# A change to a kernel

A Trainium2 kernel in raw Bass. Each change is traced through the code before it is run; then its result is given, and at the end why.

## The kernel

This version passes the check below. Parts that the changes do not touch are left out, as marked.

~~~python
from contextlib import ExitStack
import concourse.bass as bass
from concourse import mybir
ALU = mybir.AluOpType
ACT = mybir.ActivationFunctionType
AX = mybir.AxisListType
F32 = mybir.dt.float32
F32R = mybir.dt.float32r
F16 = mybir.dt.float16
BF16 = mybir.dt.bfloat16
P = 128
EPS = 1e-5
HEADS = 16
LAG = 3
DMA = 16
def at_least(eng, sem, value):
    if isinstance(value, int) and value <= 0:
        return
    eng.wait_ge(sem, value)
def xattn_ffn(nc, x, ctx, norm_g, norm_b, tnorm_g, tnorm_b, Wq, bq, Wk, bk, Wv, bv,
              U1, V1, b1, U2, V2, b2, out):
    B, T, D = x.shape
    N, L = ctx.shape[1], ctx.shape[2]
    HD = D // HEADS
    RANK, F = V1.shape
    assert D == 512 and RANK == P and HD == 32
    DC, LC, FC = D // P, L // P, F // P
    TB = 512
    TT = TB // P
    BLOCKS = B * T // TB
    PER_B = T // TB
    G = HEADS // 4
    J = 4
    KS = 3 * HD + 2
    VW = HD + 1
    HALF = HEADS // 2
    SCALE = float(HD) ** -0.5
    xf = x.rearrange("b t d -> (b t) d")
    of = out.rearrange("b t d -> (b t) d")
    with ExitStack() as stack:
        def sb(name, shape, dt=F32):
            return stack.enter_context(nc.sbuf_tensor(name, shape, dt))
        def psum(name):
            return stack.enter_context(nc.psum_tensor(name, [P, 512], F32))
        def sem(name):
            return stack.enter_context(nc.semaphore(name))
        wq = sb("wq", [P, 2, DC, D], F32R)
        u1 = sb("u1", [P, 2, DC, RANK], F32R)
        v1 = sb("v1", [P, 2, F], F32R)
        u2 = sb("u2", [P, 2, FC, RANK], F32R)
        v2 = sb("v2", [P, 2, D], F32R)
        bqs = sb("bqs", [P, DC])
        b1s = sb("b1s", [P, FC])
        q_bias = sb("q_bias", [P, DC])
# ... lines 55 to 69 stand in the diff
        kbd = sb("kbd", [P, G, J * N], F32R)
        vs = sb("vs", [N, HEADS, 3, VW], BF16)
        st1 = sb("st1", [P, TT, 6])
        mv1 = sb("mv1", [P, TT, 2])
        ln1 = sb("ln1", [P, 6, TT])
        st2 = ytmp[:, 0, 0:TT * 6].rearrange("p (t s) -> p t s", t=TT)
        mv2 = sb("mv2", [P, TT, 2])
        ln2 = sb("ln2", [P, 4, TT])
        rinv = sb("rinv", [P, 2, 2, HALF])
        mneg = ytmp[:, 1, 0:TT * HEADS].rearrange("p (t h) -> p t h", t=TT)
        msp = ytmp[:, 1, TT * HEADS:3 * TT * HEADS].rearrange("p (t h) -> p t h", t=TT)
        mrow = ytmp[0:2 * HEADS, 0, :]
        pair = [psum(f"pair{i}") for i in range(2)]
        sc = [psum(f"sc{i}") for i in range(2)]
        dv = [psum(f"dv{i}") for i in range(4)]
        k_dram = nc.dram_tensor("k_dram", (2, P, G, B, N), F32, kind="Internal").ap()
        v_dram = nc.dram_tensor("v_dram", (B, N, HEADS * 3 * VW), BF16, kind="Internal").ap()
# ... lines 87 to 96 left out
        u1_raw = stage(DC, RANK, P)
        u2_raw = stage(FC, RANK, P)
        v1_raw = x1[:, :, :].rearrange("p t d -> p (t d)")
        qflat = ql[:, :, :].rearrange("p g t -> p (g t)")
# ... lines 101 to 111 stand in the diff
        ks_in = sem("ks_in"); kbd_in = sem("kbd_in"); vs_in = sem("vs_in")
        q_in = sem("q_in"); m_in = sem("m_in")
        consts = sem("consts"); cleared = sem("cleared"); const_step = sem("const_step")
        setup_pe = sem("setup_pe"); setup_dve = sem("setup_dve"); setup_step = sem("setup_step")
# ... lines 116 to 133 stand in the diff
        Q_DMAS, K_DMAS, KBD_DMAS = 3 * J, 3 * J, J
        class Turn:
            def __init__(self, k, has_next=True, has_x=True):
                self.k, self.has_next, self.has_x = k, has_next, has_x
                if has_next:
                    p0 = PROLOGUE_PAIR + 14 * k
                    self.q, self.t2, self.pu1, self.pu2, self.t1 = p0, p0 + 4, p0 + 8, p0 + 9, p0 + 10
# ... lines 141 to 149 stand in the diff
        last = Turn(BLOCKS - 1, has_next=False, has_x=False)
        def run(eng, body):
            body(first)
# ... lines 153 to 156 left out
        T1_FIRST, Q_FIRST, T1_SECOND = 0, 4, 8
        block = stack.enter_context(nc.Block())
        @block.sync
        def _(sp):
            def tokens(ap, j):
                return ap[bass.ds(j * TB, TB), :].rearrange("(t p) d -> p t d", p=P)
# ... lines 163 to 173 left out
            def stack_q():
                for row, part in ((0, qh), (HD, ql), (2 * HD, qh)):
                    for j in range(J):
                        sp.dma_start(qs[row:row + HD, j].bitcast(F32),
                                     part[HD * j:HD * (j + 1)].bitcast(F32)).then_inc(q_in, DMA)
            def stack_max():
                for part in range(2):
# ... lines 181 to 187 stand in the diff
                sp.dma_start(dst, src).then_inc(vec_in, DMA)
            sp.dma_start(wq_raw, Wq.rearrange("(c p) n -> p c n", p=P)).then_inc(wq_in, DMA)
# ... lines 190 to 196 stand in the diff
            sp.dma_start(v1_raw, V1).then_inc(v1_in, DMA)
            for g in range(G):
# ... lines 199 to 246 stand in the diff
            def three(o, w, m, first_pass, last_pass, names=None):
                pe.matmul(o, w(0), m(0), start=first_pass, stop=False)
                pe.matmul(o, w(0), m(1), start=False, stop=False)
                return pe.matmul(o, w(1), m(0), start=False, stop=last_pass)
            def pair_bank(use, u):
                at_least(pe, pair_lo, use - 1)
                return pair[u % 2]
            def dv_bank(use, u):
# ... lines 255 to 261 stand in the diff
                    bank = pair_bank(use + c, c)
# ... lines 263 to 277 stand in the diff
                pe.matmul(bank[:, 0:J * N], qh[:, g, P * tt:P * (tt + 1)], kbd[:, g, :],
                          start=True, stop=True).then_inc(dv_full, 1)
            def turn_max(use, blk):
                pe.wait_ge(m_lo, blk + 1)
                at_least(pe, dv_free, use - 3)
# ... lines 283 to 297 stand in the diff
                for b in range(B):
                    mm = pe.transpose(dv[c][:, N * b:N * (b + 1)], c_nrm[:, b, P * c:P * (c + 1)], ident[0:N, 0:N])
                mm.then_inc(setup_pe, 1)
            pe.wait_ge(wq_in, DMA)
            pe.wait_ge(vec_in, DMA * 7)
            for g in range(G):
                for c in range(DC):
                    mm = pe.matmul(dv[3][:, g:g + 1], wq_raw[:, c, P * g:P * (g + 1)], nb[:, c:c + 1],
                                   start=(c == 0), stop=(c == DC - 1))
            mm.then_inc(setup_pe, 1)
            pe.wait_ge(wkv_in, DMA * 2)
            pe.wait_ge(setup_dve, LC)
            for g in range(G):
                for c in range(LC):
# ... lines 312 to 329 stand in the diff
            for s in range(TT * G):
                max_pass(0, s)
            pe.wait_ge(norm1, TT * 2)
            turn_x(T1_SECOND)
# ... lines 334 to 347 stand in the diff
                        bank = dv_bank(t.pv + u, u)
                        if t is not first and u == 0:
                            pe.wait_ge(vs_in, DMA * k)
                        for hh in range(HALF):
                            h = HALF * half + hh
                            if tt == 0:
                                pe.wait_ge(pl_odd if h % 2 else pl_even, HALF * k + h // 2 + 1)
                            o = bank[:, VW * hh:VW * (hh + 1)]
                            w = [pw[0:N, i, TB * h + P * tt:TB * h + P * (tt + 1)] for i in range(2)]
                            terms = [(0, 0), (0, 1), (0, 2), (1, 0), (1, 1)]
# ... lines 358 to 371 stand in the diff
                    pe.wait_ge(pair_hi, t.q + G)
                    pe.wait_ge(kbd_in, DMA * KBD_DMAS * (k + 2))
                for s in range(FC + LAG):
                    if s < FC:
                        bank = sc_bank(t.v1 + s, s)
                        three(bank[:], lambda i: v1[:, i, P * s:P * (s + 1)], lambda i: mid[:, i, :],
                              True, True).then_inc(sc_full, 1)
                        if t.has_next:
                            max_pass(t.sa, s)
                    if s >= LAG:
                        f = s - LAG
# ... lines 383 to 404 stand in the diff
                act.wait_ge(pair_full, use + 1)
                if bias is None:
                    act.activation(o, pair[u % 2][:], ACT.Copy).then_inc(pair_hi, 1)
                else:
                    act.activation(o, pair[u % 2][:], ACT.Identity, bias=bias).then_inc(pair_hi, 1)
# ... lines 410 to 417 left out
            act.wait_ge(setup_dve, LC + 1)
            for g in range(G):
                high(Q_FIRST + g, g, qh[:, g, :], q_bias[:, g:g + 1])
            for c in range(DC):
# ... lines 422 to 456 stand in the diff
                        high(t.t1 + c, c, xt[:, 0, c, :])
            run(act, body)
        @block.vector
        def _(dve):
            def low(use, u, o, hi, bias=None):
                dve.wait_ge(pair_hi, use + 1)
                if bias is None:
                    dve.tensor_tensor(o, pair[u % 2][:], hi.bitcast(F32), ALU.subtract).then_inc(pair_lo, 1)
                else:
                    dve.scalar_tensor_tensor(out=o, in0=pair[u % 2][:], scalar=bias, in1=hi.bitcast(F32),
                                             op0=ALU.add, op1=ALU.subtract).then_inc(pair_lo, 1)
            def stats(src, st, mv, part, done, n):
                for tt in range(TT):
                    ins = dve.bn_stats(st[:, tt, :], src[:, tt, :])
                ins.then_inc(part, 1)
                dve.wait_ge(part, n + 1)
                dve.nop().then_inc(dve_waited, 1)
                for tt in range(TT):
                    ins = dve.bn_aggr(mv[:, tt, :], st[:, tt, :])
                ins.then_inc(done, 1)
# ... lines 477 to 482 left out
            def split_max(blk, use):
                dve.wait_ge(dv_free, use)
                hi, lo = msp[:, :, 0:HEADS], msp[:, :, HEADS:2 * HEADS]
                dve.tensor_copy(hi.bitcast(F32R), mneg).then_inc(m_hi, 1)
                dve.wait_ge(m_hi, blk + 1)
                dve.tensor_tensor(lo.bitcast(F32R), mneg, hi, ALU.subtract).then_inc(m_lo, 1)
# ... lines 489 to 499 stand in the diff
            ins.then_inc(ctx_stats, 1)
            dve.wait_ge(ctx_stats, 1)
            for b in range(B):
                ins = dve.bn_aggr(mv2[0:N, b, :], st2[0:N, b, :])
            ins.then_inc(ctx_stats, 1)
            dve.wait_ge(ctx_coef, 2)
            for b in range(B):
                ins = dve.tensor_scalar(c_nrm[:, b, :], c_raw[:, b, :], mv2[0:N, b, 0:1], ln2[0:N, 1, b:b + 1],
# ... lines 508 to 517 left out
            for c in range(DC):
                ins = dve.tensor_scalar(wq[:, 0, c, :], wq_raw[:, c, :], ng[:, c:c + 1], None, ALU.mult)
            ins.then_inc(wq_hi, 1)
            dve.wait_ge(wq_hi, 1)
            for c in range(DC):
                ins = dve.scalar_tensor_tensor(out=wq[:, 1, c, :], in0=wq_raw[:, c, :], scalar=ng[:, c:c + 1],
                                               in1=wq[:, 0, c, :].bitcast(F32), op0=ALU.mult, op1=ALU.subtract)
# ... lines 525 to 540 stand in the diff
                vf = ytmp[0:N, 1, :].rearrange("n (h d) -> n h d", h=HEADS)
                if n:
                    dve.wait_ge(v_saved, DMA * n)
                dve.wait_ge(setup_pe, LC + 1 + G + n + 1)
                dve.tensor_tensor(ytmp[0:N, 1, :], dv[n][0:N, :], bv_all, ALU.add).then_inc(m_red, 1)
                step += 1
                dve.wait_ge(m_red, step)
                for i in range(3):
                    part = vs[:, :, i, 0:HD]
                    dve.tensor_copy(part, vf).then_inc(m_red, 1)
                    step += 1
                    dve.wait_ge(m_red, step)
                    if i < 2:
                        dve.tensor_tensor(vf, vf, part, ALU.subtract).then_inc(m_red, 1)
# ... lines 555 to 567 stand in the diff
            for c in range(DC):
# ... lines 569 to 591 stand in the diff
                        u = 2 * tt + half
                        bank = dv[u % 4][:, 0:HALF * VW].rearrange("p (h w) -> p h w", w=VW)
                        dve.wait_ge(dv_full, t.pv + u + 1)
                        dve.reciprocal(rinv[:, tt % 2, half, :], bank[:, :, HD]).then_inc(rinv_done, 1)
                        dve.wait_ge(rinv_done, 2 * TT * k + u + 1)
                        dve.tensor_tensor(
                            ytmp[:, tt % 2, 256 * half:256 * (half + 1)].rearrange("p (h d) -> p h d", d=HD),
                            bank[:, :, 0:HD],
                            rinv[:, tt % 2, half, :].unsqueeze(2).to_broadcast([P, HALF, HD]),
# ... lines 601 to 622 stand in the diff
                if t.has_next:
                    save_max(k + 1, t.mt)
# ... lines 625 to 635 stand in the diff
                mean, var = mv1[:, :, 0], mv1[:, :, 1]
                s = LN1_STEPS * n
                pool.nop().then_inc(pool_waited, 1)
                pool.tensor_scalar(ln1[:, 0, :], var, EPS, 1.0, ALU.add, ALU.mult).then_inc(ln1_step, 1)
                pool.wait_ge(ln1_step, s + 1)
                pool.tensor_tensor(ln1[:, 1, :], ln1[:, 0, :], mhalf[:], ALU.pow).then_inc(ln1_step, 1)
                pool.wait_ge(ln1_step, s + 2)
                pool.tensor_tensor(ln1[:, 2, :], var, ln1[:, 1, :], ALU.mult).then_inc(ln1_step, 1)
                pool.wait_ge(ln1_step, s + 3)
                pool.tensor_tensor(ln1[:, 3, :], ln1[:, 2, :], ln1[:, 1, :], ALU.mult).then_inc(ln1_step, 1)
                pool.wait_ge(ln1_step, s + 4)
                pool.nop().then_inc(pool_waited, 1)
                pool.tensor_scalar(ln1[:, 0, :], ln1[:, 3, :], EPS, 1.0, ALU.add, ALU.mult).then_inc(ln1_step, 1)
                pool.wait_ge(ln1_step, s + 5)
                pool.tensor_tensor(ln1[:, 2, :], ln1[:, 0, :], mhalf[:], ALU.pow).then_inc(ln1_step, 1)
                pool.wait_ge(ln1_step, s + 6)
                pool.tensor_tensor(ln1[:, 4, :], ln1[:, 1, :], ln1[:, 2, :], ALU.mult).then_inc(ln1_step, 1)
                pool.wait_ge(ln1_step, s + 7)
                pool.tensor_tensor(ln1[:, 3, :], mean, ln1[:, 4, :], ALU.mult).then_inc(ln1_step, 1)
                pool.wait_ge(ln1_step, s + 8)
                pool.nop().then_inc(pool_waited, 1)
                pool.tensor_scalar(ln1[:, 5, :], ln1[:, 3, :], -1.0, 0.0, ALU.mult, ALU.add).then_inc(ln1_step, 1)
# ... lines 658 to 664 stand in the diff
            pool.wait_ge(const_step, 1)
            pool.affine_select(out=ident[:], in_=ident[:], compare_op=ALU.not_equal, fill=1.0, base=0,
# ... lines 667 to 681 left out
            for n, (w, w_raw) in enumerate(((u1, u1_raw), (v2, v2_raw[:, 0, :]), (u2, u2_raw), (v1, v1_raw))):
                pool.wait_ge(w_hi, n + 1)
                pool.tensor_tensor(w[:, 1], w_raw, w[:, 0].bitcast(F32), ALU.subtract).then_inc(w_lo, 1)
                if n == 1:
                    pool.wait_ge(st1_done, 2)
                    coefficients1(1)
                    pool.wait_ge(pair_full, T1_FIRST + DC)
                    for tt in range(TT):
                        normalise(tt)
# ... lines 691 to 705 stand in the diff
                pool.wait_ge(ln2_step, s + 2)
                pool.tensor_tensor(ln2[:, 2, :], mv2[:, :, 0], ln2[:, 1, :], ALU.mult).then_inc(ln2_step, 1)
# ... lines 708 to 728 stand in the diff
        'L0_ffn_U1', 'L0_ffn_V1', 'L0_ffn_b1', 'L0_ffn_U2', 'L0_ffn_V2', 'L0_ffn_b2']
_CHUNKED = {'L0_xattn_norm_g', 'L0_xattn_norm_b', 'L0_xattn_tnorm_g', 'L0_xattn_tnorm_b', 'L0_xattn_bq',
# ... lines 731 to 750 left out
~~~

## The check

Each version is built for the chip and then run in the instruction-level simulator with its race detector on. The run must end, and the outputs must be finite and agree with the reference within bounds. A version can fail by a data race, a semaphore race, a deadlock, NaN or inf, wrong values, a read of memory that it has not written, or a refusal by the build. The simulator fills memory that was never written with NaN and refuses most reads of bytes that still belong to an earlier tile.

## Change 1, to the kernel above

~~~diff
--- before.py
+++ after.py
@@ -55,15 +55,15 @@
         b2_all = sb("b2_all", [P, D])
         ident = sb("ident", [P, P])
         mhalf = sb("mhalf", [P, TT])
-        xa = sb("xa", [P, TT, D])
         x1 = sb("x1", [P, TT, D])
         xn = sb("xn", [P, TT, D])
         ytmp = sb("ytmp", [P, 2, D])
         xt = sb("xt", [P, 2, DC, TB], F32R)
+        x1t = sb("x1t", [P, 2, DC, TB], F32R)
         qh = sb("qh", [P, G, TB], F32R)
         ql = sb("ql", [P, G, TB])
-        qs = sb("qs", [KS, J, G, TB], F32R)
-        pt = sb("pt", [P, 4, TB])
+        qs = sb("qs", [P, J, G, TB], F32R)
+        pt = xn[0:N]
         pw = sb("pw", [P, 2, HEADS * TB], F16)
         mid = sb("mid", [P, 2, TB], F32R)
         ks = sb("ks", [KS, J, G, N], F32R)
@@ -101,11 +101,12 @@
         c_raw = qflat[0:N, 0:B * L].rearrange("p (b l) -> p b l", b=B)
         c_nrm = qflat[0:N, B * L:2 * B * L].rearrange("p (b l) -> p b l", b=B)
         c_t = qflat[:, 2 * B * L:2 * B * L + LC * B * N].rearrange("p (c n) -> p c n", c=LC)
-        kf = pt[:, 0, 0:B * N]
-        k_hl = pt[:, 1, 0:2 * B * N].rearrange("p (i n) -> p i n", i=2)
-        bv_all = pt[0:N, 2, :]
-        ng, nb, tg, tb, bks = (pt[:, 3, 4 * i:4 * i + n] for i, n in enumerate((DC, DC, LC, LC, DC)))
-        xa_in = sem("xa_in"); x1_in = sem("x1_in"); out_done = sem("out_done")
+        vecs = 2 * B * L + LC * B * N
+        ng, nb, tg, tb, bks = (qflat[:, vecs + 4 * i:vecs + 4 * i + n] for i, n in enumerate((DC, DC, LC, LC, DC)))
+        kf = ytmp[:, 0, 0:B * N]
+        k_hl = [qs[:, g, 0:2, 0:B * N] for g in range(G)]
+        bv_all = b2_all[0:N, :]
+        x_in = sem("x_in"); x1_in = sem("x1_in"); out_done = sem("out_done")
         ctx_in = sem("ctx_in"); vec_in = sem("vec_in"); row_in = sem("row_in")
         wq_in = sem("wq_in"); wkv_in = sem("wkv_in"); v1_in = sem("v1_in"); ffn_in = sem("ffn_in")
         k_saved = sem("k_saved"); v_saved = sem("v_saved")
@@ -116,18 +117,18 @@
         ctx_stats = sem("ctx_stats"); ctx_coef = sem("ctx_coef")
         w_hi = sem("w_hi"); w_lo = sem("w_lo"); wq_hi = sem("wq_hi"); wq_lo = sem("wq_lo")
         pair_full = sem("pair_full"); pair_hi = sem("pair_hi"); pair_lo = sem("pair_lo")
-        sc_full = sem("sc_full"); sc_free = sem("sc_free")
+        sc_full = sem("sc_full"); sc_done = sem("sc_done")
         dv_full = sem("dv_full"); dv_free = sem("dv_free")
-        exp_done = sem("exp_done"); ph_done = sem("ph_done")
+        ph_odd = sem("ph_odd")
         pl_even = sem("pl_even"); pl_odd = sem("pl_odd")
         st1_part = sem("st1_part"); st1_done = sem("st1_done"); ln1_step = sem("ln1_step")
         norm1 = sem("norm1")
         rinv_done = sem("rinv_done"); x1_sum = sem("x1_sum")
         st2_part = sem("st2_part"); st2_done = sem("st2_done"); ln2_step = sem("ln2_step")
         norm2 = sem("norm2"); x1_b2 = sem("x1_b2")
-        gelu_done = sem("gelu_done"); h_hi = sem("h_hi"); h_even = sem("h_even"); h_odd = sem("h_odd")
+        h_hi = sem("h_hi"); h_even = sem("h_even"); h_odd = sem("h_odd")
         u2_done = sem("u2_done")
-        m_red = sem("m_red"); m_hi = sem("m_hi"); m_lo = sem("m_lo"); m_row = sem("m_row")
+        m_red = sem("m_red"); m_hi = sem("m_hi"); m_lo = sem("m_lo")
         dve_waited = sem("dve_waited"); pool_waited = sem("pool_waited")
         LN1_STEPS, LN2_STEPS = 9, 4
         PROLOGUE_PAIR, PROLOGUE_DV = 3 * 4, TT * G + TT
@@ -141,9 +142,10 @@
                 else:
                     p0 = PROLOGUE_PAIR + 14 * k - 4
                     self.q, self.t2, self.pu1, self.pu2, self.t1 = None, p0, p0 + 4, p0 + 5, None
-                d0 = PROLOGUE_DV + 32 * k
-                self.pv, self.sa, self.mt = d0, d0 + 8, d0 + 24
-                self.v2 = d0 + 28 if has_next else d0 + 8
+                self.pu2_before = PROLOGUE_PAIR + 14 * (k - 1) + 9
+                d0 = PROLOGUE_DV - TT + 32 * k
+                self.v2, self.pv, self.sa, self.mt = d0, d0 + 4, d0 + 12, d0 + 28
+                self.v2_last = d0 + 12
                 self.sb, self.v1 = 32 * k, 32 * k + 16
         first = Turn(0)
         last_x = Turn(BLOCKS - 2, has_x=False)
@@ -181,7 +183,7 @@
                     sp.dma_start(qs[3 * HD + part:3 * HD + part + 1].bitcast(F32)
                                  .rearrange("p j g t -> p (j g) t"),
                                  mrow[HEADS * part:HEADS * (part + 1), :]).then_inc(m_in, DMA)
-            sp.dma_start(xa[:], tokens(xf, 0)).then_inc(xa_in, DMA)
+            sp.dma_start(xn[:], tokens(xf, 0)).then_inc(x_in, DMA)
             sp.dma_start(c_raw, ctx.rearrange("b n l -> n b l")).then_inc(ctx_in, DMA)
             for dst, src in ((ng, norm_g), (nb, norm_b), (tg, tnorm_g), (tb, tnorm_b), (bqs[:], bq),
                              (bks, bk), (b1s[:], b1)):
@@ -190,7 +192,6 @@
             sp.dma_start(wk_raw, Wk.rearrange("(c p) n -> p c n", p=P)).then_inc(wkv_in, DMA)
             sp.dma_start(wv_raw, Wv.rearrange("(c p) n -> p c n", p=P)).then_inc(wkv_in, DMA)
             sp.dma_start(bv_all, bv.rearrange("(a d) -> a d", a=1).to_broadcast([N, D])).then_inc(row_in, DMA)
-            sp.dma_start(b2_all[:], b2.rearrange("(a d) -> a d", a=1).to_broadcast([P, D])).then_inc(row_in, DMA)
             sp.dma_start(u1_raw, U1.rearrange("(c p) n -> p c n", p=P)).then_inc(ffn_in, DMA)
             sp.dma_start(v2_raw[:, 0, :], V2).then_inc(ffn_in, DMA)
             sp.dma_start(u2_raw, U2.rearrange("(c p) n -> p c n", p=P)).then_inc(ffn_in, DMA)
@@ -199,48 +200,54 @@
                 sp.wait_ge(setup_dve, LC + 1 + g + 1)
                 for part in range(2):
                     sp.dma_start(k_dram[part, :, g].rearrange("p b n -> p (b n)"),
-                                 k_hl[:, part, :]).then_inc(k_saved, DMA)
-            for n, b in enumerate(reversed(range(B))):
-                sp.wait_ge(setup_dve, LC + 1 + G + n + 1)
-                sp.dma_start(v_dram[b], vs[:].rearrange("n h i w -> n (h i w)")).then_inc(v_saved, DMA)
+                                 k_hl[g][:, part, :].bitcast(F32)).then_inc(k_saved, DMA)
+            sp.wait_ge(pair_full, T1_FIRST + DC)
+            sp.dma_start(xn[:], tokens(xf, 1)).then_inc(x_in, DMA)
             sp.wait_ge(k_saved, DMA * 2 * G)
             sp.wait_ge(cleared, 2)
             load_diagonal(0)
             load_keys(0)
-            sp.wait_ge(norm1, TT)
-            sp.dma_start(xa[:], tokens(xf, 1)).then_inc(xa_in, DMA)
             sp.wait_ge(pair_lo, Q_FIRST + G)
             stack_q()
-            sp.wait_ge(m_row, 1)
+            for n, b in enumerate(reversed(range(B))):
+                sp.wait_ge(setup_dve, LC + 1 + G + n + 1)
+                sp.dma_start(v_dram[b], vs[:].rearrange("n h i w -> n (h i w)")).then_inc(v_saved, DMA)
+            sp.dma_start(b2_all[:], b2.rearrange("(a d) -> a d", a=1).to_broadcast([P, D])).then_inc(row_in, DMA)
+            sp.wait_ge(dv_free, PROLOGUE_DV)
             stack_max()
             def body(t):
                 k = t.k
-                if t is first:
-                    sp.wait_ge(w_lo, 4)
-                at_least(sp, out_done, DMA * k)
-                sp.dma_start(x1[:], tokens(xf, k)).then_inc(x1_in, DMA)
                 if t is not first:
-                    sp.wait_ge(dv_full, t.pv)
+                    sp.wait_ge(dv_full, t.v2)
                     sp.dma_start(vs[:].rearrange("n h i w -> n (h i w)"),
                                  v_dram[bass.ds(k // PER_B, 1)].rearrange("b n f -> (b n) f")
                                  ).then_inc(vs_in, DMA)
                 else:
                     sp.wait_ge(v_saved, DMA * B)
-                if t.has_x:
-                    sp.wait_ge(norm1, TT * (k + 2))
-                    sp.dma_start(xa[:], tokens(xf, k + 2)).then_inc(xa_in, DMA)
-                if t.has_next:
-                    sp.wait_ge(dv_full, t.pv)
+                if t.has_next:
+                    sp.wait_ge(dv_full, t.v2)
                     load_diagonal((k + 1) // PER_B)
+                if t is first:
+                    sp.wait_ge(w_lo, 4)
+                else:
+                    sp.wait_ge(dv_free, t.v2 + TT)
+                    sp.dma_start(tokens(of, k - 1), x1[:]).then_inc(out_done, DMA)
+                    sp.wait_ge(out_done, DMA * k)
+                sp.dma_start(x1[:], tokens(xf, k)).then_inc(x1_in, DMA)
+                if t.has_next:
                     sp.wait_ge(sc_full, t.sb + HEADS)
                     load_keys((k + 1) // PER_B)
                     sp.wait_ge(pair_lo, t.q + G)
                     stack_q()
-                    sp.wait_ge(m_row, k + 2)
+                if t.has_x:
+                    sp.wait_ge(pair_full, t.t2 + DC)
+                    sp.dma_start(xn[:], tokens(xf, k + 2)).then_inc(x_in, DMA)
+                if t.has_next:
+                    sp.wait_ge(dv_free, t.mt + TT)
                     stack_max()
-                sp.wait_ge(dv_free, t.v2 + TT)
-                sp.dma_start(tokens(of, k), x1[:]).then_inc(out_done, DMA)
             run(sp, body)
+            sp.wait_ge(dv_free, last.v2_last + TT)
+            sp.dma_start(tokens(of, BLOCKS - 1), x1[:]).then_inc(out_done, DMA)
             sp.wait_ge(out_done, DMA * BLOCKS)
         @block.tensor
         def _(pe):
@@ -255,7 +262,7 @@
                 at_least(pe, dv_free, use - 3)
                 return dv[u % 4]
             def sc_bank(use, u):
-                at_least(pe, sc_free, use - 1)
+                at_least(pe, sc_done, use - 1)
                 return sc[u % 2]
             def turn_x(use):
                 for c in range(DC):
@@ -263,15 +270,15 @@
                     for tt in range(TT):
                         mm = pe.transpose(bank[:, P * tt:P * (tt + 1)], xn[:, tt, P * c:P * (c + 1)], ident[:])
                     mm.then_inc(pair_full, 1)
-            def project_q(use, g, between=None):
-                bank = pair_bank(use + g, g)
-                for c in range(DC):
-                    mm = three(bank[:], lambda i: wq[:, i, c, P * g:P * (g + 1)],
-                               lambda i: xt[:, i, c, :], c == 0, c == DC - 1)
-                    if c == DC - 1:
-                        mm.then_inc(pair_full, 1)
-                    if between:
-                        between(c)
+            def project_q(use, g, c, x_use):
+                if c == 0:
+                    pair_bank(use + g, g)
+                if g == 0:
+                    pe.wait_ge(pair_lo, x_use + c + 1)
+                mm = three(pair[g % 2][:], lambda i: wq[:, i, c, P * g:P * (g + 1)],
+                           lambda i: xt[:, i, c, :], c == 0, c == DC - 1)
+                if c == DC - 1:
+                    mm.then_inc(pair_full, 1)
             def max_pass(use, s):
                 tt, g = divmod(s, G)
                 bank = dv_bank(use + s, s)
@@ -283,15 +290,19 @@
                 for tt in range(TT):
                     mm = pe.transpose(dv[0][0:2 * HEADS, P * tt:P * (tt + 1)], msp[:, tt, :], ident[:])
                 mm.then_inc(dv_full, TT)
-            def scores(t, g, j):
-                h = J * g + j
+            def scores(t, h):
+                g, j = divmod(h, J)
                 bank = sc_bank(t.sb + h, h)
                 if h == 0:
                     pe.wait_ge(q_in, DMA * Q_DMAS * (t.k + 1))
                     pe.wait_ge(m_in, DMA * 2 * (t.k + 1))
                     pe.wait_ge(ks_in, DMA * K_DMAS * (t.k + 1))
-                pe.matmul(bank[0:N, :], ks[:, j, g, :], qs[:, j, g, :],
+                pe.matmul(bank[0:N, :], ks[:, j, g, :], qs[0:KS, j, g, :],
                           start=True, stop=True).then_inc(sc_full, 1)
+            def output_rows(use, tt):
+                bank = dv_bank(use + tt, tt)
+                three(bank[:], lambda i: mid[:, i, P * tt:P * (tt + 1)], lambda i: v2[:, i, :],
+                      True, True).then_inc(dv_full, 1)
             pe.wait_ge(consts, 1)
             pe.wait_ge(setup_step, 1)
             for c in range(LC):
@@ -312,18 +323,18 @@
                     mm = pe.matmul((pair + sc)[g][:, 0:B * N], wk_raw[:, c, P * g:P * (g + 1)], c_t[:, c, :],
                                    start=(c == 0), stop=(c == LC - 1))
                 mm.then_inc(setup_pe, 1)
+            pe.wait_ge(norm1, TT)
+            pe.wait_ge(setup_dve, LC + 1 + 2)
+            turn_x(T1_FIRST)
+            pe.wait_ge(wq_lo, 1)
+            for g in range(G):
+                for c in range(DC):
+                    project_q(Q_FIRST, g, c, T1_FIRST)
             for n, b in enumerate(reversed(range(B))):
                 for c in range(LC):
                     mm = pe.matmul(dv[n][0:N, :], c_t[:, c, N * b:N * (b + 1)], wv_raw[:, c, :],
                                    start=(c == 0), stop=(c == LC - 1))
                 mm.then_inc(setup_pe, 1)
-            pe.wait_ge(norm1, TT)
-            pe.wait_ge(setup_dve, LC + 1 + 2)
-            turn_x(T1_FIRST)
-            pe.wait_ge(pair_lo, T1_FIRST + DC)
-            pe.wait_ge(wq_lo, 1)
-            for g in range(G):
-                project_q(Q_FIRST, g)
             pe.wait_ge(pair_hi, Q_FIRST + G)
             pe.wait_ge(kbd_in, DMA * KBD_DMAS)
             pe.wait_ge(setup_dve, LC + 1 + G + B)
@@ -334,14 +345,17 @@
             turn_max(TT * G, 0)
             def body(t):
                 k = t.k
-                if t.has_next:
-                    pe.wait_ge(pair_lo, t.q)
-                    for g in range(G):
-                        project_q(t.q, g, lambda j: scores(t, g, j))
-                else:
-                    for g in range(G):
-                        for j in range(J):
-                            scores(t, g, j)
+                if t is not first:
+                    pe.wait_ge(pair_lo, t.pu2_before + 1)
+                    output_rows(t.v2, 0)
+                    output_rows(t.v2, 1)
+                for h in range(HEADS):
+                    scores(t, h)
+                    if h < 2:
+                        if t is not first:
+                            output_rows(t.v2, 2 + h)
+                    elif h < 2 + (G - 1) * DC and t.has_next:
+                        project_q(t.q, (h - 2) // DC, (h - 2) % DC, t.q - DC)
                 for tt in range(TT):
                     for half in range(2):
                         u = 2 * tt + half
@@ -358,14 +372,17 @@
                             for n, (i, v) in enumerate(terms):
                                 mm = pe.matmul(o, w[i], vs[:, h, v, :], start=(n == 0), stop=(n == len(terms) - 1))
                         mm.then_inc(dv_full, 1)
+                if t.has_next:
+                    for c in range(DC):
+                        project_q(t.q, G - 1, c, t.q - DC)
                 pe.wait_ge(norm2, TT * (k + 1))
                 turn_x(t.t2)
-                pe.wait_ge(pair_lo, t.t2 + DC)
                 if t is first:
                     pe.wait_ge(w_lo, 4)
                 bank = pair_bank(t.pu1, 0)
                 for c in range(DC):
-                    mm = three(bank[:], lambda i: u1[:, i, c, :], lambda i: xt[:, i, c, :], c == 0, c == DC - 1)
+                    pe.wait_ge(pair_lo, t.t2 + c + 1)
+                    mm = three(bank[:], lambda i: u1[:, i, c, :], lambda i: x1t[:, i, c, :], c == 0, c == DC - 1)
                 mm.then_inc(pair_full, 1)
                 pe.wait_ge(pair_lo, t.pu1 + 1)
                 if t.has_next:
@@ -383,22 +400,18 @@
                         if f == 0:
                             acc = pair_bank(t.pu2, 1)
                         pe.wait_ge(h_odd if f % 2 else h_even, FC // 2 * k + f // 2 + 1)
-                        mm = three(acc[:], lambda i: u2[:, i, f, :], lambda i: xt[:, i, f % 4, :],
+                        mm = three(acc[:], lambda i: u2[:, i, f, :], lambda i: x1t[:, i, f % 4, :],
                                    f == 0, f == FC - 1)
-                        mm.then_inc(u2_done, 1)
-                pe.wait_ge(u2_done, FC * (k + 1))
-                pe.nop().then_inc(pair_full, 1)
+                        mm.then_inc(u2_done if f < FC - 1 else pair_full, 1)
                 if t.has_next:
                     turn_max(t.mt, k + 1)
                 if t.has_x:
                     pe.wait_ge(norm1, TT * (k + 3))
                     turn_x(t.t1)
-                pe.wait_ge(pair_lo, t.pu2 + 1)
-                for tt in range(TT):
-                    bank = dv_bank(t.v2 + tt, tt)
-                    three(bank[:], lambda i: mid[:, i, P * tt:P * (tt + 1)], lambda i: v2[:, i, :],
-                          True, True).then_inc(dv_full, 1)
             run(pe, body)
+            pe.wait_ge(pair_lo, last.pu2 + 1)
+            for tt in range(TT):
+                output_rows(last.v2_last, tt)
         @block.scalar
         def _(act):
             def high(use, u, o, bias=None):
@@ -422,35 +435,39 @@
                 high(T1_SECOND + c, c, xt[:, 0, c, :])
             def body(t):
                 k = t.k
-                for g in range(G):
-                    for j in range(J):
-                        h = J * g + j
-                        act.wait_ge(sc_full, t.sb + h + 1)
-                        at_least(act, pl_odd if h % 2 else pl_even, HALF * k + (h - 4) // 2 + 1)
-                        act.activation(pt[0:N, h % 4, :], sc[h % 2][0:N, :], ACT.Exp).then_inc(exp_done, 1)
-                        act.wait_ge(exp_done, HEADS * k + h + 1)
-                        act.nop().then_inc(sc_free, 1)
-                    if t.has_next:
+                for h in range(HEADS):
+                    act.wait_ge(sc_full, t.sb + h + 1)
+                    at_least(act, pl_odd if h % 2 else pl_even, HALF * k + (h - 4) // 2 + 1)
+                    ins = act.activation(pt[:, h % 4, :], sc[h % 2][0:N, :], ACT.Exp)
+                    if h % 2 == 0:
+                        ins = act.activation(pw[0:N, 0, TB * h:TB * (h + 1)], sc[0][0:N, :], ACT.Exp)
+                    ins.then_inc(sc_done, 1)
+                    if t.has_next and h > 2 and (h - 2) % DC == DC - 1:
+                        g = (h - 2) // DC
                         if g == 0:
                             act.wait_ge(q_in, DMA * Q_DMAS * (k + 1))
                         high(t.q + g, g, qh[:, g, :], q_bias[:, g:g + 1])
+                if t.has_next:
+                    high(t.q + G - 1, G - 1, qh[:, G - 1, :], q_bias[:, G - 1:G])
                 act.wait_ge(ln2_step, LN2_STEPS * (k + 1))
                 for tt in range(TT):
                     act.activation(xn[:, tt, :], x1[:, tt, :], ACT.Identity, bias=ln2[:, 3, tt:tt + 1],
                                    scale=ln2[:, 1, tt:tt + 1]).then_inc(norm2, 1)
                 for c in range(DC):
-                    high(t.t2 + c, c, xt[:, 0, c, :])
+                    high(t.t2 + c, c, x1t[:, 0, c, :])
                 high(t.pu1, 0, mid[:, 0, :])
                 if t.has_next:
                     act.wait_ge(q_in, DMA * Q_DMAS * (k + 2))
                 for f in range(FC):
                     act.wait_ge(sc_full, t.v1 + f + 1)
                     if f >= 4:
-                        act.wait_ge(h_odd if f % 2 else h_even, FC // 2 * k + (f - 4) // 2 + 1)
-                    act.activation(ql[:, f % 4, :], sc[f % 2][:], ACT.Gelu_apprx_tanh,
-                                   bias=b1s[:, f:f + 1]).then_inc(gelu_done, 1)
-                    act.wait_ge(gelu_done, FC * k + f + 1)
-                    act.nop().then_inc(sc_free, 1)
+                        act.wait_ge(u2_done, (FC - 1) * k + f - 3)
+                    ins = act.activation(ql[:, f % 4, :], sc[f % 2][:], ACT.Gelu_apprx_tanh,
+                                         bias=b1s[:, f:f + 1])
+                    if f % 2 == 0:
+                        ins = act.activation(x1t[:, 0, f % 4, :], sc[0][:], ACT.Gelu_apprx_tanh,
+                                             bias=b1s[:, f:f + 1])
+                    ins.then_inc(sc_done, 1)
                 high(t.pu2, 1, mid[:, 0, :])
                 if t.has_x:
                     for c in range(DC):
@@ -489,11 +506,9 @@
             def save_max(blk, use):
                 at_least(dve, m_in, DMA * 2 * blk)
                 dve.wait_ge(dv_full, use + TT)
-                dve.tensor_copy(mrow, dv[0][0:2 * HEADS, :]).then_inc(m_row, 1)
-                dve.wait_ge(m_row, blk + 1)
-                dve.nop().then_inc(dv_free, TT)
-            dve.wait_ge(xa_in, DMA)
-            stats(xa, st1, mv1, st1_part, st1_done, 0)
+                dve.tensor_copy(mrow, dv[0][0:2 * HEADS, :]).then_inc(dv_free, TT)
+            dve.wait_ge(x_in, DMA)
+            stats(xn, st1, mv1, st1_part, st1_done, 0)
             dve.wait_ge(ctx_in, DMA)
             for b in range(B):
                 ins = dve.bn_stats(st2[0:N, b, :], c_raw[:, b, :])
@@ -525,16 +540,18 @@
             ins.then_inc(wq_lo, 1)
             for g in range(G):
                 dve.wait_ge(setup_pe, LC + 1 + g + 1)
-                if g:
-                    dve.wait_ge(k_saved, DMA * 2 * g)
+                dve.wait_ge(setup_dve, LC + 1 + g)
                 dve.tensor_scalar(kf, (pair + sc)[g][:, 0:B * N], bks[:, g:g + 1], SCALE,
                                   ALU.add, ALU.mult).then_inc(m_red, 1)
                 dve.wait_ge(m_red, 2 * g + 1)
-                dve.tensor_copy(k_hl[:, 0, :].bitcast(F32R), kf).then_inc(m_red, 1)
+                dve.tensor_copy(k_hl[g][:, 0, :], kf).then_inc(m_red, 1)
                 dve.wait_ge(m_red, 2 * g + 2)
-                dve.tensor_tensor(k_hl[:, 1, :].bitcast(F32R), kf, k_hl[:, 0, :],
-                                  ALU.subtract).then_inc(setup_dve, 1)
-            dve.wait_ge(row_in, DMA * 2)
+                dve.tensor_tensor(k_hl[g][:, 1, :], kf, k_hl[g][:, 0, :].bitcast(F32), ALU.subtract).then_inc(setup_dve, 1)
+            for c in range(DC):
+                low(T1_FIRST + c, c, xt[:, 1, c, :], xt[:, 0, c, :])
+            for g in range(G):
+                low(Q_FIRST + g, g, ql[:, g, :].bitcast(F32R), qh[:, g, :], q_bias[:, g:g + 1])
+            dve.wait_ge(row_in, DMA)
             dve.wait_ge(cleared, 3)
             step = 2 * G
             for n, b in enumerate(reversed(range(B))):
@@ -555,13 +572,9 @@
                         step += 1
                         dve.wait_ge(m_red, step)
                 dve.nop().then_inc(setup_dve, 1)
-            for c in range(DC):
-                low(T1_FIRST + c, c, xt[:, 1, c, :], xt[:, 0, c, :])
-            for g in range(G):
-                low(Q_FIRST + g, g, ql[:, g, :].bitcast(F32R), qh[:, g, :], q_bias[:, g:g + 1])
-            dve.wait_ge(xa_in, DMA * 2)
+            dve.wait_ge(x_in, DMA * 2)
             dve.wait_ge(norm1, TT)
-            stats(xa, st1, mv1, st1_part, st1_done, 1)
+            stats(xn, st1, mv1, st1_part, st1_done, 1)
             for s in range(TT * G):
                 reduce_max(0, s)
             split_max(0, TT * G)
@@ -569,23 +582,28 @@
                 low(T1_SECOND + c, c, xt[:, 1, c, :], xt[:, 0, c, :])
             save_max(0, TT * G)
             dve.wait_ge(w_lo, 4)
+            def output_rows(blk, use, tt):
+                if tt == 0:
+                    dve.wait_ge(x1_b2, TT * (blk + 1))
+                dve.wait_ge(dv_full, use + tt + 1)
+                dve.tensor_tensor(x1[:, tt, :], dv[tt][:], x1[:, tt, :], ALU.add).then_inc(dv_free, 1)
             def body(t):
                 k = t.k
-                for g in range(G):
-                    for j in range(J):
-                        h = J * g + j
-                        dve.wait_ge(exp_done, HEADS * k + h + 1)
+                if t is not first:
+                    output_rows(k - 1, t.v2, 0)
+                    output_rows(k - 1, t.v2, 1)
+                for h in range(HEADS):
+                    if h < 2 and t is not first:
+                        output_rows(k - 1, t.v2, 2 + h)
+                    if h % 2:
+                        dve.wait_ge(sc_done, t.sb + h + 1)
                         hi, lo = (pw[0:N, i, TB * h:TB * (h + 1)] for i in range(2))
-                        dve.tensor_copy(hi, pt[0:N, h % 4, :]).then_inc(ph_done, 1)
-                        if h % 2:
-                            dve.wait_ge(ph_done, HEADS * k + h + 1)
-                            dve.tensor_tensor(lo, pt[0:N, h % 4, :], hi, ALU.subtract).then_inc(pl_odd, 1)
-                    if t.has_next:
+                        dve.tensor_copy(hi, pt[:, h % 4, :]).then_inc(ph_odd, 1)
+                        dve.wait_ge(ph_odd, HALF * k + h // 2 + 1)
+                        dve.tensor_tensor(lo, pt[:, h % 4, :], hi, ALU.subtract).then_inc(pl_odd, 1)
+                    if t.has_next and h > 2 and (h - 2) % DC == DC - 1:
+                        g = (h - 2) // DC
                         low(t.q + g, g, ql[:, g, :].bitcast(F32R), qh[:, g, :], q_bias[:, g:g + 1])
-                    if t.has_x and g == G - 2:
-                        dve.wait_ge(xa_in, DMA * (k + 3))
-                        dve.wait_ge(norm1, TT * (k + 2))
-                        stats(xa, st1, mv1, st1_part, st1_done, k + 2)
                 dve.wait_ge(x1_in, DMA * (k + 1))
                 for tt in range(TT):
                     for half in range(2):
@@ -601,22 +619,44 @@
                             ALU.mult).then_inc(dv_free, 1)
                     dve.wait_ge(dv_free, t.pv + 2 * tt + 2)
                     dve.tensor_tensor(x1[:, tt, :], x1[:, tt, :], ytmp[:, tt % 2, :], ALU.add).then_inc(x1_sum, 1)
-                dve.wait_ge(x1_sum, TT * (k + 1))
-                stats(x1, st2, mv2, st2_part, st2_done, k)
+                    dve.wait_ge(x1_sum, TT * k + tt + 1)
+                    ins = dve.bn_stats(st2[:, tt, :], x1[:, tt, :])
+                ins.then_inc(st2_part, 1)
+                dve.wait_ge(st2_part, k + 1)
+                dve.nop().then_inc(dve_waited, 1)
+                for tt in range(TT):
+                    ins = dve.bn_aggr(mv2[:, tt, :], st2[:, tt, :])
+                ins.then_inc(st2_done, 1)
+                if t.has_next:
+                    low(t.q + G - 1, G - 1, ql[:, G - 1, :].bitcast(F32R), qh[:, G - 1, :], q_bias[:, G - 1:G])
                 for c in range(DC):
-                    low(t.t2 + c, c, xt[:, 1, c, :], xt[:, 0, c, :])
+                    low(t.t2 + c, c, x1t[:, 1, c, :], x1t[:, 0, c, :])
                 low(t.pu1, 0, mid[:, 1, :], mid[:, 0, :])
                 for f in range(FC):
-                    dve.wait_ge(gelu_done, FC * k + f + 1)
-                    if f >= 4:
-                        dve.wait_ge(u2_done, FC * k + f - 3)
-                    dve.tensor_copy(xt[:, 0, f % 4, :], ql[:, f % 4, :]).then_inc(h_hi, 1)
+                    if f % 2:
+                        dve.wait_ge(sc_done, t.v1 + f + 1)
+                        if f >= 4:
+                            dve.wait_ge(u2_done, (FC - 1) * k + f - 3)
+                        dve.tensor_copy(x1t[:, 0, f % 4, :], ql[:, f % 4, :]).then_inc(h_hi, 1)
                     if t.has_next:
                         reduce_max(t.sa, f)
-                    if f % 2 == 0:
-                        dve.wait_ge(h_hi, FC * k + f + 1)
-                        dve.tensor_tensor(xt[:, 1, f % 4, :], ql[:, f % 4, :], xt[:, 0, f % 4, :].bitcast(F32),
-                                          ALU.subtract).then_inc(h_even, 1)
+                    if f % 2:
+                        dve.wait_ge(h_hi, FC // 2 * k + f // 2 + 1)
+                        dve.tensor_tensor(x1t[:, 1, f % 4, :], ql[:, f % 4, :], x1t[:, 0, f % 4, :].bitcast(F32),
+                                          ALU.subtract).then_inc(h_odd, 1)
+                    if t.has_x:
+                        if f == 4:
+                            dve.wait_ge(x_in, DMA * (k + 3))
+                        if 4 <= f < 4 + TT:
+                            ins = dve.bn_stats(st1[:, f - 4, :], xn[:, f - 4, :])
+                        if f == 4 + TT - 1:
+                            ins.then_inc(st1_part, 1)
+                        if f == 4 + TT:
+                            dve.wait_ge(st1_part, k + 3)
+                            dve.nop().then_inc(dve_waited, 1)
+                            for tt in range(TT):
+                                ins = dve.bn_aggr(mv1[:, tt, :], st1[:, tt, :])
+                            ins.then_inc(st1_done, 1)
                 if t.has_next:
                     split_max(k + 1, t.sa + TT * G)
                 low(t.pu2, 1, mid[:, 1, :], mid[:, 0, :])
@@ -625,11 +665,9 @@
                 if t.has_x:
                     for c in range(DC):
                         low(t.t1 + c, c, xt[:, 1, c, :], xt[:, 0, c, :])
-                dve.wait_ge(x1_b2, TT * (k + 1))
-                for tt in range(TT):
-                    dve.wait_ge(dv_full, t.v2 + tt + 1)
-                    dve.tensor_tensor(x1[:, tt, :], dv[tt % 4][:], x1[:, tt, :], ALU.add).then_inc(dv_free, 1)
             run(dve, body)
+            for tt in range(TT):
+                output_rows(BLOCKS - 1, last.v2_last, tt)
         @block.gpsimd
         def _(pool):
             def coefficients1(n):
@@ -658,7 +696,7 @@
                 pool.wait_ge(ln1_step, s + 9)
             def normalise(tt):
                 pool.nop().then_inc(pool_waited, 1)
-                pool.tensor_scalar(xn[:, tt, :], xa[:, tt, :], ln1[:, 4, tt:tt + 1], ln1[:, 5, tt:tt + 1],
+                pool.tensor_scalar(xn[:, tt, :], xn[:, tt, :], ln1[:, 4, tt:tt + 1], ln1[:, 5, tt:tt + 1],
                                    ALU.mult, ALU.add).then_inc(norm1, 1)
             pool.memset(mhalf[:], -0.5)
             pool.memset(ident[:], 0.0).then_inc(const_step, 1)
@@ -691,15 +729,12 @@
             def body(t):
                 k = t.k
                 for h in range(0, HEADS, 2):
-                    pool.wait_ge(ph_done, HEADS * k + h + 1)
+                    pool.wait_ge(sc_done, t.sb + h + 1)
                     hi, lo = (pw[0:N, i, TB * h:TB * (h + 1)] for i in range(2))
-                    pool.tensor_tensor(lo, pt[0:N, h % 4, :], hi, ALU.subtract).then_inc(pl_even, 1)
-                if t.has_x:
-                    pool.wait_ge(st1_done, k + 3)
-                    coefficients1(k + 2)
+                    pool.tensor_tensor(lo, pt[:, h % 4, :], hi, ALU.subtract).then_inc(pl_even, 1)
                 pool.wait_ge(st2_done, k + 1)
+                pool.nop().then_inc(pool_waited, 1)
                 s = LN2_STEPS * k
-                pool.nop().then_inc(pool_waited, 1)
                 pool.tensor_scalar(ln2[:, 0, :], mv2[:, :, 1], EPS, 1.0, ALU.add, ALU.mult).then_inc(ln2_step, 1)
                 pool.wait_ge(ln2_step, s + 1)
                 pool.tensor_tensor(ln2[:, 1, :], ln2[:, 0, :], mhalf[:], ALU.pow).then_inc(ln2_step, 1)
@@ -708,21 +743,22 @@
                 pool.wait_ge(ln2_step, s + 3)
                 pool.nop().then_inc(pool_waited, 1)
                 pool.tensor_scalar(ln2[:, 3, :], ln2[:, 2, :], -1.0, 0.0, ALU.mult, ALU.add).then_inc(ln2_step, 1)
-                pool.wait_ge(norm2, TT * (k + 1))
-                chores = [("b2", tt) for tt in range(TT)] + ([("ln", tt) for tt in range(TT)] if t.has_x else [])
                 for n in range(FC // 2):
-                    f = 2 * n + 1
-                    pool.wait_ge(h_hi, FC * k + f + 1)
-                    pool.tensor_tensor(xt[:, 1, f % 4, :], ql[:, f % 4, :], xt[:, 0, f % 4, :].bitcast(F32),
-                                       ALU.subtract).then_inc(h_odd, 1)
-                    if n < len(chores):
-                        what, tt = chores[n]
-                        if what == "b2":
-                            pool.tensor_tensor(x1[:, tt, :], x1[:, tt, :], b2_all[:], ALU.add).then_inc(x1_b2, 1)
-                        else:
-                            if tt == 0:
-                                pool.wait_ge(pair_full, t.t2 + DC)
-                            normalise(tt)
+                    f = 2 * n
+                    pool.wait_ge(sc_done, t.v1 + f + 1)
+                    pool.tensor_tensor(x1t[:, 1, f % 4, :], ql[:, f % 4, :], x1t[:, 0, f % 4, :].bitcast(F32),
+                                       ALU.subtract).then_inc(h_even, 1)
+                    if n < TT:
+                        if n == 0:
+                            pool.wait_ge(norm2, TT * (k + 1))
+                            if t is first:
+                                pool.wait_ge(row_in, DMA * 2)
+                        pool.tensor_tensor(x1[:, n, :], x1[:, n, :], b2_all[:], ALU.add).then_inc(x1_b2, 1)
+                    elif t.has_x:
+                        if n == TT:
+                            pool.wait_ge(st1_done, k + 3)
+                            coefficients1(k + 2)
+                        normalise(n - TT)
             run(pool, body)
 _INS = ['x', 'ctx_768', 'L0_xattn_norm_g', 'L0_xattn_norm_b', 'L0_xattn_tnorm_g', 'L0_xattn_tnorm_b',
         'L0_xattn_Wq', 'L0_xattn_bq', 'L0_xattn_Wk', 'L0_xattn_bk', 'L0_xattn_Wv', 'L0_xattn_bv',
~~~

### Trace

1. The hunks in diff order.
- Buffers: `xa` goes, `x1t` comes, `qs` grows from KS to P partitions, and `pt` becomes `xn[0:N]`.
- Setup aliases: the small vectors move into `qflat`, `kf` into `ytmp[:, 0]`, `k_hl` into `qs`, and `bv_all` into `b2_all`.
- Semaphores: `sc_done` replaces `sc_free`, `exp_done` and `gelu_done`; `ph_odd` replaces `ph_done`; `m_row` goes.
- Turn indices: `v2` moves to the head of the next turn, and `v2_last` is new.
- SP: x is loaded into `xn`, the V save and the `b2_all` load come later, and the output store moves into the next turn.
- PE: `project_q` is cut by c, `output_rows` is new, and the setup V matmuls move behind the first Q projection.
- ACT: Exp and Gelu write a second, narrow copy for even indices.
- DVE: the setup `low` calls move ahead of V, the x1 `bn_stats` moves into the attention loop, and the norm-1 statistics move into the f loop.
- Pool: it takes the even halves, with new places for b2 and `normalise`.

2. Space per partition: `xa` gives back 4·512·4 = 8192 bytes and `pt` 8192, while `x1t` takes 2·4·512·4 = 16384. `qs` keeps the same bytes per partition. The net is zero, so space closes.

3. Is `xn` safe as x buffer, Exp buffer and norm-2 buffer at once? SP reloads it after `sp.wait_ge(pair_full, t.t2 + DC)`, once the transposes have read it. Exp of the next turn follows ACT's `high(t.t1 + c, ...)`, which waits for the t1 transposes. ACT's norm-2 write follows `ln2_step`. That chain runs back through `st2_done` and `dv_full` to PE's waits on all `pl_even` and `pl_odd`, so the readers of `pt` are done. This closes.

4. Counts of `sc_done`: each turn adds 16 for scores and 16 for Gelu, matching `self.sb, self.v1 = 32 * k, 32 * k + 16`. At use 2, `at_least(pe, sc_done, use - 1)` asks for 1, the release of the same bank by use 0. For even h both Exps read `sc[0]` and the second carries the increment. ACT is strict FIFO and the wait is on the later instruction of that queue. The counts agree.

5. `u2_done` rises FC-1 = 15 times a turn. For f = 4 the wait is 15k + 1, the matmul of f = 0; for f = 15 it is 15k + 12, that of f = 11. Both slots f % 4 are free. The last matmul increments `pair_full`, which `high(t.pu2, ...)` expects. This closes.

6. dv indices: PROLOGUE_DV - TT = 16, so turn 0 has v2 = 16, pv = 20, sa = 28 and mt = 44. Turn 1 has v2 = 48, which follows mt + TT = 48. For the last turn v2_last = d0 + 12 follows pv's eight uses. The numbering is continuous.

7. Setup aliases that look risky. `k_hl[g]` lies in `qs`; SP waits `k_saved, DMA * 2 * G` before `stack_q()`. `bv_all` lies in `b2_all`; SP waits for the last V `setup_dve` before loading b2. `row_in` at 16 can be met only by the bv load, because b2 is issued after V. These close.

8. The setup V matmuls move. PE now runs `turn_x(T1_FIRST)`, then all `project_q(Q_FIRST, g, c, T1_FIRST)`, and only then `pe.matmul(dv[n][0:N, :], c_t[:, c, N * b:N * (b + 1)], wv_raw[:, c, :], ...)`. Where is `c_t` at that time? The lines are `qflat = ql[:, :, :].rearrange(...)` and `c_t = qflat[:, 2 * B * L:...]`, neither changed. So `c_t` is part of `ql`.

9. Who writes `ql` then? DVE's moved loop: `low(Q_FIRST + g, g, ql[:, g, :].bitcast(F32R), qh[:, g, :], ...)`. Over g = 0..3 it writes all G·TB = 2048 columns, so wherever `c_t` starts, it is covered. Each `low` waits only `pair_hi, use + 1`, hence for the Q projection of the same g and ACT's copy of it.

10. Does anything order the V matmuls before those writes? Take g = 3. PE's last Q matmul increments `pair_full` to 8, ACT's `high` raises `pair_hi`, and DVE writes `ql[:, 3, :]`. PE meanwhile goes straight on to V with no wait between. DVE first waits for V at `dve.wait_ge(setup_pe, LC + 1 + G + n + 1)`, which stands after the lows. There is no edge from V to the lows, nor from low 3 to V.

11. For g = 0 and 1 the banks add an edge: `pair_bank(use + g, g)` at g = 2 waits for `pair_lo` of g = 0, and at g = 3 for g = 1. Any part of `c_t` in columns 0 to 1023 is therefore overwritten before V reads it. Any part in columns 1024 to 2047 is read by V with no order against lows 2 and 3. B, L and N are not printed as numbers. The input name `ctx_768` suggests L = 768; with the 2048 columns available that forces B = 1 and puts `c_t` at column 1536, entirely inside g = 3. That is the unordered case.

12. Could ACT delay enough by an unseen wait? The printed `high` calls for Q follow `act.wait_ge(setup_dve, LC + 1)`. DVE reaches the V values LC + 1 + G + n + 1 only after its lows, so a wait for them before `high` could not be met. The old order, with DVE's V before the lows, supplied the missing edge. The Trainium skill's overview states that the engines are independent and that unsynchronised access to the same memory is a real hazard. The suspicion stands.

13. The x1 statistics inside the attention loop: `ins = dve.bn_stats(st2[:, tt, :], x1[:, tt, :])`, with `st2 = ytmp[:, 0, 0:TT * 6]` unchanged. At tt = 0 it writes `ytmp[:, 0, 0:6]`, at tt = 1 columns 6 to 11. At tt = 2, half = 0, the product writes `ytmp[:, 0, 0:256]` over both. `bn_aggr` for tt = 0 and 1 then reads attention values as statistics. A negative variance raised to -0.5 in `ln2` would give NaN, and otherwise the values are wrong. This is certain too, but first met in turn 0.

14. Remaining places: Pool's b2 add waits `norm2`, so ACT has read x1. The norm-1 statistics at f = 4 wait `x_in, DMA * (k + 3)`, and `normalise` waits `st1_done`. These close.

15. Weighing: two faults stand. The overwritten `st2` spoils turn 0's second norm on every schedule. Earlier, in setup, V's reads of `c_t` and DVE's writes of `ql` share bytes with no ordering semaphore. With the likely shapes that is a race on every schedule; were `c_t` wholly in the first 1024 columns it would instead be an ordered overwrite and wrong values. The race in setup is met first, so the forecast is a data race between PE reading `c_t` and DVE's `low(Q_FIRST + g, ...)`.

Verdict before the run: it fails with a data race (chance of passing: 3 in 100).

### Result

The version failed with a data race.

~~~text
RaceCondition: Single-core race (core 0)
WRITE(ql) without proper synchronization with prior op READ(ql) which is PE instruction #99, but this WRITE is only synchronized with PE instructions through #98.
Prior Instruction I-458 :  PE Matmult out=[dt.float32@dv0_set:[[512, 77], [1, 512]]] in=[dt.float32@pw_set+3584:[[8192, 128], [1, 512]], dt.float32@ql_set+1613:[[2048, 128], [1, 77]]] start_tensor_calc=True stop_tensor_calc=False tile_size=(128, 128) tile_position=(0, 0) 
Current Instruction I-4093 : DVE TensorScalarPtr wait:S[pair_hi]>=8 out=[dt.float32r@ql_set+1536:[[2048, 128], [1, 512]]] in=[dt.float32@pair1_set:[[512, 128], [1, 512]], dt.float32@q_bias_set+3:[[4, 128], [1, 1]], dt.float32@qh_set+1536:[[2048, 128], [1, 512]]] op0=AluOpType.add reverse0=False op1=AluOpType.subtract reverse1=False apply_transpose=False is_tensor_scalar_addr=False is_scalar_tensor_tensor=True is_tensor_tensor_scan=False negate_second_output=False  update:S[pair_lo]++1
~~~

## Trying a fix

Steps 9 to 12 found this: PE #99 reads `ql_set+1613`, `c_t` for b = 1, c = 0, while DVE writes `ql_set+1536` after `pair_hi` 8, ordered only through PE #98. The write needs all V `setup_pe` counts. Step 13's `st2` overwrite needs storage outside `ytmp`: idle `st1`, after `st1_done` in setup.

~~~diff
--- before.py
+++ after.py
@@ -73,5 +73,5 @@
         mv1 = sb("mv1", [P, TT, 2])
         ln1 = sb("ln1", [P, 6, TT])
-        st2 = ytmp[:, 0, 0:TT * 6].rearrange("p (t s) -> p t s", t=TT)
+        st2 = st1
         mv2 = sb("mv2", [P, TT, 2])
         ln2 = sb("ln2", [P, 4, TT])
@@ -510,4 +510,5 @@
             dve.wait_ge(x_in, DMA)
             stats(xn, st1, mv1, st1_part, st1_done, 0)
+            dve.wait_ge(st1_done, 1)
             dve.wait_ge(ctx_in, DMA)
             for b in range(B):
@@ -551,4 +552,6 @@
                 low(T1_FIRST + c, c, xt[:, 1, c, :], xt[:, 0, c, :])
             for g in range(G):
+                if g == G - 1:
+                    dve.wait_ge(setup_pe, LC + 1 + G + B)
                 low(Q_FIRST + g, g, ql[:, g, :].bitcast(F32R), qh[:, g, :], q_bias[:, g:g + 1])
             dve.wait_ge(row_in, DMA)
~~~

PE reaches the V matmuls without needing Q low 3, so the new wait orders all `c_t` reads before that write and forms no cycle. `st2` rows now survive until `bn_aggr`; the two uses of `st1` alternate, and space does not grow. The remaining risks are setup lines left out and a further fault among the many moved waits that the early race hid. The printed counts agree, so a pass is likelier than not. Chance of passing: 77 in 100.

The patched version passed the check.

The run confirms that the patched version passes the check; it was not run on a chip. The patch cures the race: low 3 now follows every V matmul. It gives up the overlap of the V matmuls with that low and with `stack_q()`, which waits for it. By the printed order, moving V before `turn_x(T1_FIRST)` on PE would also order the race; that was not run. `st2 = st1` and the `st1_done` wait were not tested alone, so no run shows either to be needed; that `st2` had to leave `ytmp` rests on the code.

## Why change 1 failed

The deciding rule comes from the code and the message: a compute engine's write must be ordered, directly or through a chain of waits or explicit drains, after every earlier reader of its bytes, through whatever alias they read. Before the change the V matmuls came ahead of the Q projection on PE, and DVE waited `setup_pe` for V before its lows.

For the statistics the rule, from the code alone, is that rows kept for `bn_aggr` need storage that nothing rewrites in between. Before the change all of `stats(x1, st2, ...)` came after the last product had been read from `ytmp`.

The Trainium skill's overview calls unsynchronised access to the same memory a real hazard, so a chip could compute a wrong V; whether the timing loses is not run.

The trace in hindsight. The forecast was right. Steps 8 to 10 decided it, and the message names their pair. Step 11 is false in "suggests L = 768" and "forces B = 1", a guess from a name. I-458 starts its accumulation at 1613, so it is c = 0 with b = 1: 1613 - 77 = 1536 = 2·B·L. With `reversed(range(B))` the first b is B - 1, so B = 2, L = 384 and LC = 3. `c_t` then covers 1536 to 1997, still wholly in g = 3, so the conclusion holds. Step 12 touches left-out lines but argues only from printed waits. Step 13's overwritten `st2` follows from the code, but its effect is not run: the race ended the failing run first, and the patched version mends both places at once. The results settle the race and the shape doubt, not step 13.

To carry over. When a change moves reads of an alias, find every writer of the same bytes under any name and check that the waits, direct or chained, still order each write against the moved reads.
